# A change to a kernel

A Trainium2 kernel in raw Bass. Each change is traced through the code before it is run; then its result is given, and at the end why.

## The inputs

From the reference program:

~~~python
kernel_name = 'mk_xattn_seq_d2_seqx_r4_2575f5'
~~~

The reference program's inputs, by name, type and shape:

~~~text
x: float32 [16, 256, 512]
ctx_2048: float32 [16, 256, 512]
L0_xattn_theta_w: float32 [128, 256]
L0_xattn_theta_b: float32 [128]
L0_xattn_phi_w: float32 [128, 256]
L0_xattn_phi_b: float32 [128]
L0_xattn_g_w: float32 [128, 256]
L0_xattn_g_b: float32 [128]
L0_xattn_w_w: float32 [256, 128]
L0_xattn_w_b: float32 [256]
L0_xattn_bn_gamma: float32 [256]
L0_xattn_bn_beta: float32 [256]
L0_xattn_bn_mean: float32 [256]
L0_xattn_bn_var: float32 [256]
L1_xattn_Wq: float32 [32, 256]
L1_xattn_bq: float32 [32]
L1_xattn_Wk: float32 [32, 256]
L1_xattn_bk: float32 [32]
L1_xattn_Wv: float32 [256, 256]
L1_xattn_bv: float32 [256]
~~~

## The kernel

This version passes the check below. Lines that stand in the diff are not repeated here, as marked.

~~~python
from collections import namedtuple
from contextlib import ExitStack
import concourse.bass as bass
from concourse import mybir
P = 128
F32 = mybir.dt.float32
F32R = mybir.dt.float32r
ALU = mybir.AluOpType
ACT = mybir.ActivationFunctionType
AX_X = mybir.AxisListType.X
EPS = 1e-5
COL_THETA_B, COL_BQ, COL_BK, COL_BV, COL_WB, COL_GAMMA, COL_BETA, COL_MEAN, COL_VAR = 0, 1, 2, 3, 5, 7, 9, 11, 13
COLS = 15
class Batch(namedtuple("Batch", "pair parity")):
    def number(self):
        return self.pair * 2 + self.parity
    def plus(self, n):
        both = self.parity + n
        return Batch(self.pair + both // 2, both % 2)
def count(batch, per_batch, done):
    return batch.number() * per_batch + done
def xattn_kernel(nc, x, ctx, w_pgv, w_pack_a, w_pack_b, CI, D, out):
    B, C, N = x.shape
    A_COLS, B_COLS = w_pack_a.shape[1], w_pack_b.shape[1]
    CK, NT, REP = C // P, N // P, P // D
    PG = 2 * CI
    assert CI == P and N == 512 and PG + C == 512 and REP == NT and B % 2 == 0
    x_rows = x.rearrange("b (k p) n -> b p k n", p=P)
    ctx_rows = ctx.rearrange("b (k p) n -> b p k n", p=P)
    out_rows = out.rearrange("b (k p) n -> b k p n", p=P)
    with ExitStack() as stack:
        def sb(name, shape, dt=F32):
            return stack.enter_context(nc.sbuf_tensor(name, shape, dt))
        def ps(name):
            return stack.enter_context(nc.psum_tensor(name, [P, 512], F32))
        def sem(name):
            return stack.enter_context(nc.semaphore(name))
        s_ps = [ps(f"s_ps{j}") for j in range(NT)]
        pv_ps = [ps(f"pv_ps{c}") for c in range(CK)]
        ring_ps = [ps(f"ring_ps{r}") for r in range(2)]
        k_ps = pv_ps[0]
        q_ps, q_st_ps = s_ps[2], s_ps[3]
# ... lines 43 to 50 stand in the diff
            ends = [sum(widths[:n + 1]) for n in range(len(widths))]
            return [pack[:, end - width:end] for end, width in zip(ends, widths)]
        wk, bpg, ident, vec = views(pack_a, (CK * D, PG, P, COLS))
        wtheta_raw, ww_raw, wq = views(pack_b, (CK * CI, CK * CI, CK * D))
        wk, wq, wtheta_raw, ww_raw = (w.rearrange("p (k n) -> p k n", k=CK) for w in (wk, wq, wtheta_raw, ww_raw))
        pgv_raw = sb("pgv_raw", [P, CK, 512])
        pgv_wh = sb("pgv_wh", [P, CK, 512], F32R)
        pgv_wl = sb("pgv_wl", [P, CK, 512], F32R)
        wtheta_h = sb("wtheta_h", [P, CK, CI], F32R)
# ... lines 60 to 67 stand in the diff
        ctx_sb = [sb(f"ctx_sb{p}", [P, CK, N]) for p in range(2)]
        ctx_h = [sb(f"ctx_h{p}", [P, CK, N], F32R) for p in range(2)]
        ctx_l = [sb(f"ctx_l{p}", [P, CK, N], F32R) for p in range(2)]
        x_h = sb("x_h", [P, CK, N], F32R)
        x_l = sb("x_l", [P, CK, N], F32R)
        phig = sb("phig", [P, NT, PG])
        theta_h = sb("theta_h", [P, N], F32R)
        theta_l = sb("theta_l", [P, N], F32R)
        mt = sb("mt", [P, CI])
        t1_h = sb("t1_h", [P, C], F32R)
        t1_l = sb("t1_l", [P, C], F32R)
        x1 = [sb(f"x1_{p}", [P, CK, N]) for p in range(2)]
        v_h = [sb(f"v_h{p}", [P, NT, C], F32R) for p in range(2)]
# ... lines 81 to 91 stand in the diff
        pack_a_loaded, pack_b_loaded = sem("pack_a_loaded"), sem("pack_b_loaded")
        pgv_loaded = sem("pgv_loaded")
        ctx_loaded = [sem(f"ctx_loaded{p}") for p in range(2)]
        x_loaded = [sem(f"x_loaded{p}") for p in range(2)]
# ... lines 96 to 115 stand in the diff
            slot(Batch(-1, 1), True, False)
            slot(Batch(0, 0), True, True)
            slot(Batch(0, 1), True, True)
            with eng.Fori(1, B // 2 - 1) as pair:
                slot(Batch(pair, 0), True, True)
                slot(Batch(pair, 1), True, True)
            slot(Batch(B // 2 - 1, 0), True, True)
            slot(Batch(B // 2 - 1, 1), False, True)
        def is_at_least(batch, n):
            return batch.number() >= n if isinstance(batch.pair, int) else True
        def is_at_most(batch, n):
            return batch.number() <= n if isinstance(batch.pair, int) else n >= B - 3
        @block.sync
        def _(sp):
            sp.dma_start(ctx_sb[0][:], ctx_rows[0]).then_inc(ctx_loaded[0], 16)
            sp.dma_start(pack_a[:], w_pack_a).then_inc(pack_a_loaded, 16)
# ... lines 132 to 137 stand in the diff
                n, p = b.number(), b.parity
                if is_at_most(b, B - 3):
                    sp.wait_ge(ctx_h_done, count(b, 1, 1))
                    sp.wait_ge(ctx_l_done, count(b, 1, 1))
                    sp.wait_ge(k_ready, count(b, 1, 1))
# ... lines 143 to 152 stand in the diff
        def _(pool):
            def split_low(b):
                pool.wait_ge(ctx_h_done, count(b, 1, 1))
                nc.gpsimd.tensor_tensor(ctx_l[b.parity][:], ctx_sb[b.parity][:], ctx_h[b.parity][:].bitcast(F32),
                                        ALU.subtract).then_inc(ctx_l_done, 1)
# ... lines 158 to 176 stand in the diff
            act.dma_start(pgv_raw[:], w_pgv.rearrange("(k p) n -> p k n", p=P)).then_inc(pgv_loaded, 16)
            act.dma_start(pack_b[:], w_pack_b).then_inc(pack_b_loaded, 16)
            act.wait_ge(ctx_loaded[0], 16)
            nc.scalar.copy(ctx_h[0][:], ctx_sb[0][:]).then_inc(ctx_h_done, 1)
            act.wait_ge(pack_a_loaded, 16)
            act.wait_ge(bn_steps, 1)
# ... lines 183 to 189 stand in the diff
                                     bias=vec[:, COL_BK:COL_BK + 1]).then_inc(kh_saved, 1)
            def save_v_high(a, j):
                act.wait_ge(pgv_ready, count(a, NT, j + 1))
# ... lines 193 to 204 stand in the diff
                    save_k_high(a)
                if layer1:
                    exponential(b, 0)
                    exponential(b, 1)
                if layer0:
                    save_v_high(a, 0)
                if layer1:
                    exponential(b, 2)
# ... lines 213 to 243 stand in the diff
        def _(dve):
            def split_high(b):
                dve.wait_ge(ctx_loaded[b.parity], (b.pair + 1) * 16)
                nc.vector.tensor_copy(ctx_h[b.parity][:], ctx_sb[b.parity][:]).then_inc(ctx_h_done, 1)
            def split_x_high(a):
                dve.wait_ge(x_loaded[a.parity], (a.pair + 1) * 16)
                if is_at_least(a, 1):
                    dve.wait_ge(theta_ready, count(a.plus(-1), 1, 1))
                nc.vector.tensor_copy(x_h[:], x_sb[a.parity][:]).then_inc(x_h_done, 1)
            steps = [0]
            var, std, inv, sq, half, scale, diff, prod = (bn[:, k, :] for k in range(8))
            def step(instruction):
                steps[0] += 1
                instruction.then_inc(bn_steps, 1)
# ... lines 258 to 263 stand in the diff
            step(nc.vector.tensor_scalar(var, col(COL_VAR), EPS, None, ALU.add))
            dve.wait_ge(pgv_loaded, 16)
            nc.vector.tensor_copy(pgv_wh[:], pgv_raw[:]).then_inc(weights_split, 1)
            dve.wait_ge(weights_split, 1)
            nc.vector.tensor_tensor(pgv_wl[:], pgv_raw[:], pgv_wh[:].bitcast(F32), ALU.subtract).then_inc(weights_split, 1)
            split_x_high(Batch(0, 0))
            dve.wait_ge(pack_b_loaded, 16)
            nc.vector.tensor_copy(wtheta_h[:], wtheta_raw).then_inc(weights_split, 1)
            dve.wait_ge(weights_split, 3)
            nc.vector.tensor_tensor(wtheta_l[:], wtheta_raw, wtheta_h[:].bitcast(F32), ALU.subtract).then_inc(weights_split, 1)
            def batch_norm():
                dve.wait_ge(std_ready, 1)
                step(nc.vector.reciprocal(inv, std))
                step(nc.vector.tensor_tensor(sq, inv, inv, ALU.mult))
                step(nc.vector.tensor_tensor(half, sq, var, ALU.mult))
                step(nc.vector.tensor_scalar(half, half, -0.5, 1.5, ALU.mult, ALU.add))
                step(nc.vector.tensor_tensor(inv, inv, half, ALU.mult))
                step(nc.vector.tensor_tensor(scale, inv, col(COL_GAMMA), ALU.mult))
                for c in range(CK):
                    nc.vector.tensor_scalar(ww_scaled[:, c, :], ww_raw[:, c, :], scale[:, c:c + 1], 1.0 / N,
# ... lines 284 to 303 stand in the diff
                nc.vector.tensor_tensor(phig[:, j, :], src[:, 0:PG], bpg, ALU.add)
                nc.vector.tensor_tensor(v_l[a.parity][:, j, :], src[:, PG:], v_h[a.parity][:, j, :].bitcast(F32),
                                        ALU.subtract).then_inc(pgv_saved, 1)
            def save_low(high_saved, a, src, bias, high, low, saved):
                dve.wait_ge(high_saved, count(a, 1, 1))
# ... lines 309 to 388 stand in the diff
            pe.wait_ge(pack_a_loaded, 16)
            def transpose_ww():
                pe.wait_ge(ww_scaled_done, CK)
# ... lines 392 to 397 stand in the diff
                        last = nc.tensor.matmul(dst[j * D:(j + 1) * D, 0:P], w[:, kk, :], src[:, kk, j * P:(j + 1) * P],
                                                start=(kk == 0), stop=(kk == CK - 1), tile_position=(0, j * D))
                return last
# ... lines 401 to 407 stand in the diff
            def split_product(dst, pairs):
                terms = [(s[i], m[j]) for i, j in ((0, 0), (0, 1), (1, 0)) for s, m in pairs]
                for n, (stationary, moving) in enumerate(terms):
                    last = nc.tensor.matmul(dst, stationary, moving, start=(n == 0), stop=(n == len(terms) - 1))
                return last
# ... lines 413 to 419 stand in the diff
                if is_at_most(a, 0):
                    pe.wait_ge(sel_steps, SEL_STEPS)
                stack_parts("k", k_h, k_l, k_ps).then_inc(k_st_ready, 1)
            def project_pgv(a, j):
                p = a.parity
                if j == 0:
                    pe.wait_ge(ctx_l_done, count(a, 1, 1))
                if j >= 2:
                    pe.wait_ge(pgv_saved, count(a, NT, j - 1))
                elif is_at_least(a, 1):
                    pe.wait_ge(x1_saved, count(a.plus(-1), CK, j + 1))
                if is_at_most(a, 0):
                    pe.wait_ge(weights_split, 2)
                split_product(bank(a, f"pgv{j}")[:],
                              [((ctx_h[p][:, kk, j * P:(j + 1) * P], ctx_l[p][:, kk, j * P:(j + 1) * P]),
                                (pgv_wh[:, kk, :], pgv_wl[:, kk, :])) for kk in range(CK)]).then_inc(pgv_ready, 1)
            def project_theta(a):
                pe.wait_ge(x_l_done, count(a, 1, 1))
                pe.wait_ge(pgv_saved, count(a, NT, 3))
                if is_at_most(a, 0):
                    pe.wait_ge(weights_split, 4)
                split_product(bank(a, "theta")[:],
                              [((wtheta_h[:, kk, :], wtheta_l[:, kk, :]), (x_h[:, kk, :], x_l[:, kk, :]))
                               for kk in range(CK)]).then_inc(theta_ready, 1)
            def product_mt(a):
                pe.wait_ge(pgv_saved, count(a, NT, NT))
                for j in range(NT):
                    last = nc.tensor.matmul(bank(a, "mt")[:, 0:CI], phig[:, j, CI:PG], phig[:, j, 0:CI],
                                            start=(j == 0), stop=(j == NT - 1))
                last.then_inc(mt_ready, 1)
            def product_t1(a):
                pe.wait_ge(thetal_saved, count(a, 1, 1))
                pe.wait_ge(mt_saved, count(a, 1, 1))
                if is_at_most(a, 0):
                    pe.wait_ge(ww_saved, 1)
                nc.tensor.matmul(bank(a, "t1")[:, 0:C], mt[:], ww[:], start=True, stop=True).then_inc(t1_ready, 1)
            def product_wy(a, c):
                if c == 0:
                    pe.wait_ge(t1l_saved, count(a, 1, 1))
                cols = slice(c * P, (c + 1) * P)
                split_product(bank(a, f"wy{c}")[:],
                              [((t1_h[:, cols], t1_l[:, cols]), (theta_h[:], theta_l[:]))]).then_inc(wy_ready, 1)
            def project_q(a):
                pe.wait_ge(x1_saved, count(a, CK, CK))
# ... lines 464 to 470 stand in the diff
                stack_parts("q", q_h, q_l, q_st_ps).then_inc(q_st_ready, 1)
            def scores(b):
# ... lines 473 to 512 stand in the diff
                ahead = layer0 and is_at_least(b, 0) and not is_at_least(b, 1)
                if layer0 and not ahead:
                    project_k(a)
                if layer1:
                    scores(b)
                if layer0 and not ahead:
                    project_pgv(a, 0)
                if layer0:
                    project_pgv(a, 1)
# ... lines 522 to 540 stand in the diff
                if layer1:
                    attend(b, 1, range(0, 5))
                else:
                    project_k(a.plus(1))
                if layer0:
                    project_q(a)
                if layer1:
                    attend(b, 1, range(5, 9))
                else:
                    project_pgv(a.plus(1), 0)
# ... lines 551 to 557 stand in the diff
    cols = [theta_b.reshape(CI, 1), np.concatenate([bq] * (P // D)).reshape(P, 1),
            np.concatenate([bk] * (P // D)).reshape(P, 1)]
    cols += [v.reshape(C // P, P).T for v in over_c]
    return np.ascontiguousarray(np.concatenate(cols, axis=1))
def kernel(**inputs):
    import numpy as np
    import concourse.bacc as bacc
    from concourse.bass_utils import run_bass_kernel_spmd
    a = {k: np.asarray(v) for k, v in inputs.items()}
    B, C, N = a["x"].shape
    CI, D = a["L0_xattn_theta_w"].shape[0], a["L1_xattn_Wq"].shape[0]
    def rows_of(w):
        return w.reshape(C // P, P, -1).transpose(1, 0, 2).reshape(P, -1)
    vectors = pack_vectors(C, CI, D, a["L0_xattn_theta_b"], a["L1_xattn_bq"], a["L1_xattn_bk"],
                           [a["L1_xattn_bv"], a["L0_xattn_w_b"], a["L0_xattn_bn_gamma"],
                            a["L0_xattn_bn_beta"], a["L0_xattn_bn_mean"], a["L0_xattn_bn_var"]])
    b_pg = np.concatenate([a["L0_xattn_phi_b"], a["L0_xattn_g_b"]])
    arrays = {
        "x_dram": a["x"],
        "ctx_dram": a["ctx_2048"],
        "w_pgv_dram": np.concatenate([a["L0_xattn_phi_w"].T, a["L0_xattn_g_w"].T, a["L1_xattn_Wv"].T], axis=1),
        "w_pack_a_dram": np.concatenate([rows_of(a["L1_xattn_Wk"].T), np.broadcast_to(b_pg, (P, 2 * CI)),
                                         np.eye(P, dtype=np.float32), vectors], axis=1),
        "w_pack_b_dram": np.concatenate([rows_of(a["L0_xattn_theta_w"].T), rows_of(a["L0_xattn_w_w"]),
                                         rows_of(a["L1_xattn_Wq"].T)], axis=1),
    }
    arrays = {k: np.ascontiguousarray(v) for k, v in arrays.items()}
    nc = bacc.Bacc("TRN2", target_bir_lowering=False, num_devices=1)
    args = [nc.dram_tensor(k, v.shape, mybir.dt.from_np(v.dtype), kind="ExternalInput").ap() for k, v in arrays.items()]
    out = nc.dram_tensor("out_dram", (B, C, N), F32, kind="ExternalOutput").ap()
    xattn_kernel(nc, *args, CI, D, out)
    r = run_bass_kernel_spmd(nc, [arrays], core_ids=[0])
    return r.results[0]["out_dram"]
~~~

## The check

Each version is built for the chip and then run in the instruction-level simulator with its race detector on. The run must end, and the outputs must be finite and agree with the reference within bounds. A version can fail by a data race, a semaphore race, a deadlock, NaN or inf, wrong values, a read of memory that it has not written, or a refusal by the build. The simulator fills memory that was never written with NaN and refuses most reads of bytes that still belong to an earlier tile.

## Change 1, to the kernel above

~~~diff
--- before.py
+++ after.py
@@ -43,8 +43,6 @@
         RING = ["pgv0", "pgv1", "pgv2", "pgv3", "theta", "mt", "t1", "wy0", "wy1"]
         def bank(batch, item):
             return ring_ps[(batch.parity * len(RING) + RING.index(item)) % 2]
-        def pt_bank(i, last_batch):
-            return [ring_ps[0], ring_ps[1], s_ps[0], s_ps[1]][i] if last_batch else s_ps[i]
         pack_a = sb("pack_a", [P, A_COLS])
         pack_b = sb("pack_b", [P, B_COLS])
         def views(pack, widths):
@@ -60,8 +58,13 @@
         wtheta_l = sb("wtheta_l", [P, CK, CI], F32R)
         ww_scaled = sb("ww_scaled", [P, CK, CI])
         ww = sb("ww", [P, C])
-        stack_sel = {(w, part): sb(f"sel_{w}_{part}", [P, NT, REP, D], F32R) for w in "qk" for part in "hl"}
-        STACK_GROUPS = {("q", "h"): (0, 1), ("q", "l"): (2, 3), ("k", "h"): (0, 2), ("k", "l"): (1, 3)}
+        STACKED = 3 * D
+        ROWS = slice(STACKED, P)
+        stack_sel = {(w, part): sb(f"sel_{w}_{part}", [P, NT, 3, D], F32R) for w in "qk" for part in "hl"}
+        STACK_GROUPS = {("q", "h"): (0, 1), ("q", "l"): (2,), ("k", "h"): (0, 2), ("k", "l"): (1,)}
+        ident_r = sb("ident_r", [P, P], F32R)
+        rowinv_sel = sb("rowinv_sel", [P, P], F32R)
+        q_bias = sb("q_bias", [P, 1])
         bn = sb("bn", [P, 8, CK])
         bn_shift = sb("bn_shift", [P, CK])
         x_sb = [sb(f"x_sb{p}", [P, CK, N]) for p in range(2)]
@@ -81,11 +84,15 @@
         v_l = [sb(f"v_l{p}", [P, NT, C], F32R) for p in range(2)]
         k_h, k_l = sb("k_h", [P, P], F32R), sb("k_l", [P, P], F32R)
         q_h, q_l = sb("q_h", [P, P], F32R), sb("q_l", [P, P], F32R)
-        k_st, q_st = sb("k_st", [P, N], F32R), sb("q_st", [P, N], F32R)
+        k_st = [sb(f"k_st{p}", [P, N], F32R) for p in range(2)]
+        q_st = sb("q_st", [P, N], F32R)
         negmax = sb("negmax", [P, NT])
         rowsum = sb("rowsum", [P, NT])
         rowinv = sb("rowinv", [P, NT])
-        probs = sb("probs", [P, NT, N])
+        row_parts = sb("row_parts", [P, NT, P], F32R)
+        exp_sink = sb("exp_sink", [P, NT, N])
+        rowinv_all = sb("rowinv_all", [P, N])
+        pt = sb("pt", [P, NT, N])
         pt_h = sb("pt_h", [P, NT, N], F32R)
         pt_l = sb("pt_l", [P, NT, N], F32R)
         out_sb = [sb(f"out_sb{p}", [P, CK, N]) for p in range(2)]
@@ -96,20 +103,25 @@
         stored = [sem(f"stored{p}") for p in range(2)]
         bn_steps, std_ready = sem("bn_steps"), sem("std_ready")
         ww_scaled_done, ww_ready, ww_saved = sem("ww_scaled_done"), sem("ww_ready"), sem("ww_saved")
-        weights_split, sel_steps = sem("weights_split"), sem("sel_steps")
-        SEL_STEPS = 3 * len(stack_sel)
+        weights_split, sel_steps, rows_filled = sem("weights_split"), sem("sel_steps"), sem("rows_filled")
+        SEL_STEPS = len(stack_sel) + 1 + sum(len(groups) for groups in STACK_GROUPS.values()) + 1
+        q_bias_ready, q_bias_saved = sem("q_bias_ready"), sem("q_bias_saved")
         ctx_h_done, ctx_l_done = sem("ctx_h_done"), sem("ctx_l_done")
         x_h_done, x_l_done = sem("x_h_done"), sem("x_l_done")
         k_ready, pgv_ready, theta_ready, mt_ready = sem("k_ready"), sem("pgv_ready"), sem("theta_ready"), sem("mt_ready")
         t1_ready, wy_ready, q_ready = sem("t1_ready"), sem("wy_ready"), sem("q_ready")
         k_st_ready, q_st_ready = sem("k_st_ready"), sem("q_st_ready")
-        s_ready, pt_ready, pv_ready = sem("s_ready"), sem("pt_ready"), sem("pv_ready")
+        s_ready, rows_ready, st_ready, pv_ready = sem("s_ready"), sem("rows_ready"), sem("st_ready"), sem("pv_ready")
+        rowinv_ready = sem("rowinv_ready")
         kh_saved, vh_saved, thetah_saved, mt_saved = sem("kh_saved"), sem("vh_saved"), sem("thetah_saved"), sem("mt_saved")
-        t1h_saved, qh_saved, exp_done, probs_done_act = sem("t1h_saved"), sem("qh_saved"), sem("exp_done"), sem("probs_done_act")
+        t1h_saved, qh_saved, exp_done, pt_done = sem("t1h_saved"), sem("qh_saved"), sem("exp_done"), sem("pt_done")
         k_st_saved, q_st_saved = sem("k_st_saved"), sem("q_st_saved")
-        pth_saved = sem("pth_saved")
-        pgv_saved, x1_saved, negmax_done, rowinv_done = sem("pgv_saved"), sem("x1_saved"), sem("negmax_done"), sem("rowinv_done")
-        ptl_saved, out_saved, probs_done_dve = sem("ptl_saved"), sem("out_saved"), sem("probs_done_dve")
+        rows_saved, rowinv_saved = sem("rows_saved"), sem("rowinv_saved")
+        pgv_saved, x1_saved, negmax_done, row_steps = sem("pgv_saved"), sem("x1_saved"), sem("negmax_done"), sem("row_steps")
+        ROW_STEPS = 5
+        pth_saved, scaled_done = sem("pth_saved"), sem("scaled_done")
+        ptl_saved = [sem("ptl_saved_dve"), sem("ptl_saved_pool")]
+        out_saved = sem("out_saved")
         kl_saved, ql_saved, thetal_saved, t1l_saved = sem("kl_saved"), sem("ql_saved"), sem("thetal_saved"), sem("t1l_saved")
         block = stack.enter_context(nc.Block())
         def run_slots(eng, slot):
@@ -132,6 +144,9 @@
             sp.dma_start(x_sb[0][:], x_rows[0]).then_inc(x_loaded[0], 16)
             sp.dma_start(ctx_sb[1][:], ctx_rows[1]).then_inc(ctx_loaded[1], 16)
             sp.dma_start(x_sb[1][:], x_rows[1]).then_inc(x_loaded[1], 16)
+            def store(b, c):
+                sp.wait_ge(out_saved, count(b, CK, c + 1))
+                sp.dma_start(out_rows[b.number(), c], out_sb[b.parity][:, c, :]).then_inc(stored[b.parity], 16)
             def slot(b, layer0, layer1):
                 if not layer1:
                     return
@@ -143,10 +158,11 @@
                     sp.dma_start(ctx_sb[p][:], ctx_rows[n + 2]).then_inc(ctx_loaded[p], 16)
                     sp.wait_ge(x1_saved, count(b, CK, CK))
                     sp.dma_start(x_sb[p][:], x_rows[n + 2]).then_inc(x_loaded[p], 16)
-                for c in range(CK):
-                    sp.wait_ge(out_saved, count(b, CK, c + 1))
-                    sp.dma_start(out_rows[n, c], out_sb[p][:, c, :]).then_inc(stored[p], 16)
+                if is_at_least(b, 1):
+                    store(b.plus(-1), 1)
+                store(b, 0)
             run_slots(sp, slot)
+            store(Batch(B // 2 - 1, 1), 1)
             for p in range(2):
                 sp.wait_ge(stored[p], 16 * CK * (B // 2))
         @block.gpsimd
@@ -158,19 +174,39 @@
             def split_x(a):
                 pool.wait_ge(x_h_done, count(a, 1, 1))
                 nc.gpsimd.tensor_tensor(x_l[:], x_sb[a.parity][:], x_h[:].bitcast(F32), ALU.subtract).then_inc(x_l_done, 1)
-            for sel in stack_sel.values():
-                nc.gpsimd.memset(sel[:].bitcast(mybir.dt.uint32), 0).then_inc(sel_steps, 1)
-            pool.wait_ge(sel_steps, len(stack_sel))
+            steps = [0]
+            def step(instruction):
+                steps[0] += 1
+                instruction.then_inc(sel_steps, 1)
+            for tensor in (*stack_sel.values(), row_parts):
+                step(nc.gpsimd.memset(tensor[:].bitcast(F32), 0.0))
+            pool.wait_ge(sel_steps, steps[0])
             pool.wait_ge(pack_a_loaded, 16)
             for key, groups in STACK_GROUPS.items():
                 for g in groups:
-                    nc.gpsimd.tensor_copy(stack_sel[key][:, :, g, :],
-                                          ident.rearrange("p (j d) -> p j d", j=NT)).then_inc(sel_steps, 1)
+                    step(nc.gpsimd.tensor_copy(stack_sel[key][:, :, g, :], ident.rearrange("p (j d) -> p j d", j=NT)))
+            step(nc.gpsimd.tensor_copy(ident_r[:], ident))
+            assert steps[0] == SEL_STEPS
             split_x(Batch(0, 0))
+            def save_pt_low(b, i):
+                pool.wait_ge(pth_saved, count(b, NT, i + 1))
+                nc.gpsimd.tensor_tensor(pt_l[:, i, :], pt[:, i, :], pt_h[:, i, :].bitcast(F32),
+                                        ALU.subtract).then_inc(ptl_saved[1], 1)
+            def add_x1(b, c):
+                pool.wait_ge(scaled_done, count(b, CK, c + 1))
+                nc.gpsimd.tensor_tensor(out_sb[b.parity][:, c, :], out_sb[b.parity][:, c, :], x1[b.parity][:, c, :],
+                                        ALU.add).then_inc(out_saved, 1)
             def slot(b, layer0, layer1):
                 if is_at_most(b, B - 3):
                     split_low(b.plus(2))
+                if layer1:
+                    save_pt_low(b, 1)
+                    save_pt_low(b, 3)
+                if is_at_most(b, B - 3):
                     split_x(b.plus(2))
+                if layer1 and layer0:
+                    for c in range(CK):
+                        add_x1(b, c)
             run_slots(pool, slot)
         @block.scalar
         def _(act):
@@ -183,7 +219,7 @@
             nc.scalar.activation(bn[:, 1, :], bn[:, 0, :], ACT.Sqrt).then_inc(std_ready, 1)
             def save_stack(ready, a, src, dst, saved):
                 act.wait_ge(ready, count(a, 1, 1))
-                nc.scalar.copy(dst[:], src[:]).then_inc(saved, 1)
+                nc.scalar.copy(dst[0:STACKED], src[0:STACKED]).then_inc(saved, 1)
             def save_k_high(a):
                 act.wait_ge(k_ready, count(a, 1, 1))
                 nc.scalar.activation(k_h[:], k_ps[:, 0:P], ACT.Identity,
@@ -193,12 +229,14 @@
                 nc.scalar.copy(v_h[a.parity][:, j, :], bank(a, f"pgv{j}")[:, PG:]).then_inc(vh_saved, 1)
             def exponential(b, j):
                 act.wait_ge(negmax_done, count(b, NT, j + 1))
-                nc.scalar.activation(probs[:, j, :], s_ps[j][:], ACT.Exp, bias=negmax[:, j:j + 1],
+                nc.scalar.activation(exp_sink[:, j, :], s_ps[j][:], ACT.Exp, bias=negmax[:, j:j + 1],
                                      accum_out=rowsum[:, j:j + 1]).then_inc(exp_done, 1)
-            def normalise(b, j):
-                act.wait_ge(rowinv_done, count(b, 2, 2))
-                nc.scalar.activation(probs[:, j, :], probs[:, j, :], ACT.Copy,
-                                     scale=rowinv[:, j:j + 1]).then_inc(probs_done_act, 1)
+            def save_rows(b):
+                act.wait_ge(rows_ready, count(b, 1, 1))
+                nc.scalar.copy(q_st[ROWS], s_ps[0][ROWS]).then_inc(rows_saved, 1)
+            def transposed_exponential(b, i):
+                act.wait_ge(st_ready, count(b, NT, i + 1))
+                nc.scalar.activation(pt[:, i, :], s_ps[i][:], ACT.Exp).then_inc(pt_done, 1)
             def slot(b, layer0, layer1):
                 a = b.plus(1)
                 if layer0:
@@ -213,31 +251,33 @@
                     exponential(b, 3)
                 if layer0:
                     save_v_high(a, 1)
-                    save_stack(k_st_ready, a, k_ps, k_st, k_st_saved)
-                if layer1 and layer0:
-                    normalise(b, 2)
-                if layer0:
+                    save_stack(k_st_ready, a, k_ps, k_st[a.parity], k_st_saved)
                     save_v_high(a, 2)
-                if layer0:
                     save_v_high(a, 3)
-                if layer1 and layer0:
-                    normalise(b, 3)
+                if layer1:
+                    save_rows(b)
+                    transposed_exponential(b, 0)
+                    transposed_exponential(b, 1)
                 if layer0:
                     act.wait_ge(theta_ready, count(a, 1, 1))
                     nc.scalar.activation(theta_h[:], bank(a, "theta")[:], ACT.Identity,
                                          bias=vec[:, COL_THETA_B:COL_THETA_B + 1]).then_inc(thetah_saved, 1)
                 if layer1:
-                    for i in range(NT):
-                        act.wait_ge(pt_ready, count(b, NT, i + 1))
-                        nc.scalar.copy(pt_h[:, i, :], pt_bank(i, not layer0)[:]).then_inc(pth_saved, 1)
+                    transposed_exponential(b, 2)
+                    transposed_exponential(b, 3)
                 if layer0:
                     act.wait_ge(mt_ready, count(a, 1, 1))
                     nc.scalar.copy(mt[:], bank(a, "mt")[:, 0:CI]).then_inc(mt_saved, 1)
                     act.wait_ge(t1_ready, count(a, 1, 1))
                     nc.scalar.copy(t1_h[:], bank(a, "t1")[:, 0:C]).then_inc(t1h_saved, 1)
+                if layer1:
+                    act.wait_ge(rowinv_ready, count(b, 1, 1))
+                    nc.scalar.copy(rowinv_all[:], s_ps[0][:]).then_inc(rowinv_saved, 1)
+                if layer0:
+                    if is_at_most(a, 0):
+                        act.wait_ge(q_bias_saved, 1)
                     act.wait_ge(q_ready, count(a, 1, 1))
-                    nc.scalar.activation(q_h[:], q_ps[:, 0:P], ACT.Identity,
-                                         bias=vec[:, COL_BQ:COL_BQ + 1]).then_inc(qh_saved, 1)
+                    nc.scalar.activation(q_h[:], q_ps[:, 0:P], ACT.Identity, bias=q_bias[:]).then_inc(qh_saved, 1)
                     save_stack(q_st_ready, a, q_st_ps, q_st, q_st_saved)
             run_slots(act, slot)
         @block.vector
@@ -258,6 +298,19 @@
                 dve.wait_ge(bn_steps, steps[0])
             def col(c):
                 return vec[:, c:c + CK]
+            fills = [0]
+            def fill(tensor, value):
+                fills[0] += 1
+                nc.vector.memset(tensor.bitcast(F32), value).then_inc(rows_filled, 1)
+            fill(rowinv_sel[:], 0.0)
+            for p in range(2):
+                fill(k_st[p][ROWS], 0.0)
+            dve.wait_ge(rows_filled, fills[0])
+            for p in range(2):
+                fill(k_st[p][STACKED:STACKED + 2], 1.0)
+            fill(rowinv_sel[STACKED:STACKED + 4], 1.0)
+            dve.wait_ge(rows_filled, fills[0])
+            fill(rowinv_sel[STACKED:STACKED + 2], 0.0)
             dve.wait_ge(ctx_h_done, 1)
             nc.vector.tensor_tensor(ctx_l[0][:], ctx_sb[0][:], ctx_h[0][:].bitcast(F32), ALU.subtract).then_inc(ctx_l_done, 1)
             dve.wait_ge(pack_a_loaded, 16)
@@ -284,20 +337,33 @@
                                             ALU.mult, ALU.mult).then_inc(ww_scaled_done, 1)
                 step(nc.vector.tensor_tensor(diff, col(COL_WB), col(COL_MEAN), ALU.subtract))
                 step(nc.vector.tensor_tensor(prod, diff, scale, ALU.mult))
-                step(nc.vector.tensor_tensor(bn_shift[:], prod, col(COL_BETA), ALU.add))
+                step(nc.vector.tensor_tensor(prod, prod, col(COL_BETA), ALU.add))
+                step(nc.vector.tensor_tensor(bn_shift[:], prod, col(COL_BV), ALU.add))
             def save_ww():
                 dve.wait_ge(ww_ready, 1)
                 nc.vector.tensor_copy(ww[:], s_ps[1][:, 0:C]).then_inc(ww_saved, 1)
+            def save_q_bias():
+                dve.wait_ge(q_bias_ready, 1)
+                nc.vector.tensor_tensor(q_bias[:], vec[:, COL_BQ:COL_BQ + 1], s_ps[0][:, 0:1],
+                                        ALU.subtract).then_inc(q_bias_saved, 1)
             def row_max(b, j):
                 dve.wait_ge(s_ready, count(b, NT, j + 1))
                 nc.vector.tensor_reduce(negmax[:, j:j + 1], s_ps[j][:], AX_X, ALU.max, negate=True).then_inc(negmax_done, 1)
-            def row_inverse(b, h):
-                dve.wait_ge(exp_done, count(b, NT, 2 * h + 2))
-                nc.vector.reciprocal(rowinv[:, 2 * h:2 * h + 2], rowsum[:, 2 * h:2 * h + 2]).then_inc(rowinv_done, 1)
-            def normalise(b, j):
-                dve.wait_ge(rowinv_done, count(b, 2, j // 2 + 1))
-                nc.vector.tensor_scalar(probs[:, j, :], probs[:, j, :], rowinv[:, j:j + 1], None,
-                                        ALU.mult).then_inc(probs_done_dve, 1)
+            def row_step(instruction):
+                instruction.then_inc(row_steps, 1)
+            def split_negmax_high(b):
+                dve.wait_ge(negmax_done, count(b, NT, NT))
+                row_step(nc.vector.tensor_copy(row_parts[:, :, STACKED], negmax[:]))
+            def split_negmax_low(b):
+                dve.wait_ge(row_steps, count(b, ROW_STEPS, 1))
+                row_step(nc.vector.tensor_tensor(row_parts[:, :, STACKED + 1], negmax[:], row_parts[:, :, STACKED].bitcast(F32), ALU.subtract))
+            def row_inverse(b):
+                dve.wait_ge(exp_done, count(b, NT, NT))
+                row_step(nc.vector.reciprocal(rowinv[:], rowsum[:]))
+                dve.wait_ge(row_steps, count(b, ROW_STEPS, 3))
+                row_step(nc.vector.tensor_copy(row_parts[:, :, STACKED + 2], rowinv[:]))
+                dve.wait_ge(row_steps, count(b, ROW_STEPS, 4))
+                row_step(nc.vector.tensor_tensor(row_parts[:, :, STACKED + 3], rowinv[:], row_parts[:, :, STACKED + 2].bitcast(F32), ALU.subtract))
             def save_pgv(a, j):
                 src = bank(a, f"pgv{j}")
                 dve.wait_ge(vh_saved, count(a, NT, j + 1))
@@ -309,80 +375,89 @@
                 if bias is None:
                     nc.vector.tensor_tensor(low[:], src, high[:].bitcast(F32), ALU.subtract).then_inc(saved, 1)
                 else:
-                    nc.vector.scalar_tensor_tensor(low[:], src, vec[:, bias:bias + 1], high[:].bitcast(F32),
+                    nc.vector.scalar_tensor_tensor(low[:], src, bias, high[:].bitcast(F32),
                                                    ALU.add, ALU.subtract).then_inc(saved, 1)
             def save_x1(a, c):
                 dve.wait_ge(wy_ready, count(a, CK, c + 1))
                 if c == 0:
                     dve.wait_ge(x_loaded[a.parity], (a.pair + 1) * 16)
+                    if is_at_least(a, 2):
+                        dve.wait_ge(out_saved, count(a.plus(-2), CK, CK))
                 nc.vector.scalar_tensor_tensor(x1[a.parity][:, c, :], bank(a, f"wy{c}")[:], bn_shift[:, c:c + 1],
                                                x_sb[a.parity][:, c, :], ALU.add, ALU.add).then_inc(x1_saved, 1)
-            def save_out(b, c):
+            def scale_out(b, c):
                 dve.wait_ge(pv_ready, count(b, CK, c + 1))
-                if c == 0 and is_at_least(b, 2):
-                    dve.wait_ge(stored[b.parity], b.pair * (16 * CK))
-                nc.vector.scalar_tensor_tensor(out_sb[b.parity][:, c, :], pv_ps[c][:], vec[:, COL_BV + c:COL_BV + c + 1],
-                                               x1[b.parity][:, c, :], ALU.add, ALU.add).then_inc(out_saved, 1)
-            def save_pt_low(b, last_batch):
-                for i in range(NT):
-                    dve.wait_ge(pth_saved, count(b, NT, i + 1))
-                    nc.vector.tensor_tensor(pt_l[:, i, :], pt_bank(i, last_batch)[:], pt_h[:, i, :].bitcast(F32),
-                                            ALU.subtract).then_inc(ptl_saved, 1)
+                if c == 0:
+                    dve.wait_ge(rowinv_saved, count(b, 1, 1))
+                    if is_at_least(b, 2):
+                        dve.wait_ge(stored[b.parity], b.pair * (16 * CK))
+                nc.vector.tensor_tensor(out_sb[b.parity][:, c, :], pv_ps[c][:], rowinv_all[:],
+                                        ALU.mult).then_inc(scaled_done, 1)
+            def add_x1(b, c):
+                dve.wait_ge(scaled_done, count(b, CK, c + 1))
+                nc.vector.tensor_tensor(out_sb[b.parity][:, c, :], out_sb[b.parity][:, c, :], x1[b.parity][:, c, :],
+                                        ALU.add).then_inc(out_saved, 1)
+            def save_pt_high(b, i):
+                dve.wait_ge(pt_done, count(b, NT, i + 1))
+                nc.vector.tensor_copy(pt_h[:, i, :], pt[:, i, :]).then_inc(pth_saved, 1)
+            def save_pt_low(b, i):
+                dve.wait_ge(pth_saved, count(b, NT, i + 1))
+                nc.vector.tensor_tensor(pt_l[:, i, :], pt[:, i, :], pt_h[:, i, :].bitcast(F32),
+                                        ALU.subtract).then_inc(ptl_saved[0], 1)
             def slot(b, layer0, layer1):
                 a = b.plus(1)
+                if layer1 and is_at_most(b, B - 3):
+                    split_high(b.plus(2))
                 if layer1:
                     row_max(b, 0)
                 if layer0:
-                    save_low(kh_saved, a, k_ps[:, 0:P], COL_BK, k_h, k_l, kl_saved)
+                    save_low(kh_saved, a, k_ps[:, 0:P], vec[:, COL_BK:COL_BK + 1], k_h, k_l, kl_saved)
                 if layer1:
                     for j in range(1, NT):
                         row_max(b, j)
+                    split_negmax_high(b)
                 else:
                     batch_norm()
                 if layer0:
                     save_pgv(a, 0)
-                else:
-                    save_out(b.plus(-1), 1)
-                if layer1:
-                    row_inverse(b, 0)
-                    if not layer0:
-                        normalise(b, 0)
-                        normalise(b, 1)
-                    row_inverse(b, 1)
-                    if layer0:
-                        normalise(b, 0)
-                    else:
-                        normalise(b, 2)
-                        normalise(b, 3)
+                if layer1:
+                    split_negmax_low(b)
+                    row_inverse(b)
                 if layer0:
                     save_pgv(a, 1)
-                    if layer1:
-                        normalise(b, 1)
                     save_pgv(a, 2)
                     save_pgv(a, 3)
                 if not layer1:
                     save_ww()
-                if is_at_most(b, B - 3):
+                    save_q_bias()
                     split_high(b.plus(2))
-                if layer0:
-                    save_low(thetah_saved, a, bank(a, "theta")[:], COL_THETA_B, theta_h, theta_l, thetal_saved)
-                if layer1:
-                    save_pt_low(b, not layer0)
+                if layer1:
+                    save_pt_high(b, 0)
+                    save_pt_low(b, 0)
+                    save_pt_high(b, 1)
+                if layer0:
+                    save_low(thetah_saved, a, bank(a, "theta")[:], vec[:, COL_THETA_B:COL_THETA_B + 1], theta_h,
+                             theta_l, thetal_saved)
+                if layer1:
+                    save_pt_high(b, 2)
+                    save_pt_low(b, 2)
+                    save_pt_high(b, 3)
                 if layer0:
                     save_low(t1h_saved, a, bank(a, "t1")[:, 0:C], None, t1_h, t1_l, t1l_saved)
                 if is_at_most(b, B - 3):
                     split_x_high(b.plus(2))
+                if layer1:
+                    scale_out(b, 0)
                 if layer0:
                     for c in range(CK):
                         save_x1(a, c)
-                if layer1:
-                    save_out(b, 0)
-                if layer0:
-                    save_low(qh_saved, a, q_ps[:, 0:P], COL_BQ, q_h, q_l, ql_saved)
-                if layer1 and not is_at_most(b, B - 3) and layer0:
-                    pass
-                elif layer1:
-                    save_out(b, 1)
+                    save_low(qh_saved, a, q_ps[:, 0:P], q_bias[:], q_h, q_l, ql_saved)
+                else:
+                    add_x1(b, 0)
+                if layer1:
+                    scale_out(b, 1)
+                if not layer0:
+                    add_x1(b, 1)
             run_slots(dve, slot)
         @block.tensor
         def _(pe):
@@ -392,6 +467,14 @@
                 for c in range(CK):
                     last = nc.tensor.transpose(s_ps[1][:, c * P:(c + 1) * P], ww_scaled[:, c, :], ident)
                 last.then_inc(ww_ready, 1)
+            def project_v_bias():
+                pe.wait_ge(pack_b_loaded, 16)
+                for kk in range(CK):
+                    for j in range(NT):
+                        last = nc.tensor.matmul(s_ps[0][j * D:(j + 1) * D, 0:1], wq[:, kk, :],
+                                                vec[:, COL_BV + kk:COL_BV + kk + 1],
+                                                start=(kk == 0), stop=(kk == CK - 1), tile_position=(0, j * D))
+                last.then_inc(q_bias_ready, 1)
             def project_32(w, src, dst):
                 for kk in range(CK):
                     for j in range(NT):
@@ -401,7 +484,7 @@
             def stack_parts(which, high, low, dst):
                 for j in range(NT):
                     for part, src in (("h", high), ("l", low)):
-                        last = nc.tensor.matmul(dst[:, j * P:(j + 1) * P],
+                        last = nc.tensor.matmul(dst[0:STACKED, j * P:(j + 1) * P],
                                                 stack_sel[which, part][:, j].rearrange("p r d -> p (r d)"), src[:],
                                                 start=(part == "h"), stop=(part == "l"))
                 return last
@@ -413,7 +496,7 @@
             def project_k(a):
                 pe.wait_ge(ctx_loaded[a.parity], (a.pair + 1) * 16)
                 if is_at_least(a, 2):
-                    pe.wait_ge(out_saved, count(a.plus(-2), CK, 1))
+                    pe.wait_ge(scaled_done, count(a.plus(-2), CK, 1))
                 project_32(wk, ctx_sb[a.parity], k_ps).then_inc(k_ready, 1)
             def stack_k(a):
                 pe.wait_ge(kl_saved, count(a, 1, 1))
@@ -464,7 +547,7 @@
                 if is_at_most(a, 0):
                     pe.wait_ge(pack_b_loaded, 16)
                 if is_at_least(a, 1):
-                    pe.wait_ge(ptl_saved, count(a.plus(-1), NT, NT))
+                    pe.wait_ge(pt_done, count(a.plus(-1), NT, NT))
                 project_32(wq, x1[a.parity], q_ps).then_inc(q_ready, 1)
             def stack_q(a):
                 pe.wait_ge(ql_saved, count(a, 1, 1))
@@ -473,40 +556,40 @@
                 pe.wait_ge(q_st_saved, count(b, 1, 1))
                 pe.wait_ge(k_st_saved, count(b, 1, 1))
                 for j in range(NT):
-                    nc.tensor.matmul(s_ps[j][:], q_st[:, j * P:(j + 1) * P], k_st[:], start=True,
-                                     stop=True).then_inc(s_ready, 1)
-            def transpose_probs(b, last_batch):
-                def block(i, j):
-                    return nc.tensor.transpose(pt_bank(i, last_batch)[:, j * P:(j + 1) * P], probs[:, j, i * P:(i + 1) * P], ident)
-                if last_batch:
-                    for j in range(NT):
-                        pe.wait_ge(probs_done_dve, count(b, 2, j + 1))
-                        for i in range(NT):
-                            done = block(i, j)
-                            if j == NT - 1:
-                                done.then_inc(pt_ready, 1)
-                else:
-                    pe.wait_ge(probs_done_dve, count(b, 2, 2))
-                    pe.wait_ge(probs_done_act, count(b, 2, 2))
-                    for i in range(NT):
-                        for j in range(NT):
-                            done = block(i, j)
-                        done.then_inc(pt_ready, 1)
+                    nc.tensor.matmul(s_ps[j][:], q_st[0:STACKED, j * P:(j + 1) * P], k_st[b.parity][0:STACKED],
+                                     start=True, stop=True).then_inc(s_ready, 1)
+            def transpose_rows(b):
+                pe.wait_ge(row_steps, count(b, ROW_STEPS, ROW_STEPS))
+                for j in range(NT):
+                    last = nc.tensor.matmul(s_ps[0][:, j * P:(j + 1) * P], row_parts[:, j, :], ident_r[:], start=True, stop=True)
+                last.then_inc(rows_ready, 1)
+            def transposed_scores(b):
+                pe.wait_ge(rows_saved, count(b, 1, 1))
+                for i in range(NT):
+                    nc.tensor.matmul(s_ps[i][:], k_st[b.parity][:, i * P:(i + 1) * P], q_st[:],
+                                     start=True, stop=True).then_inc(st_ready, 1)
+            def spread_rowinv(b):
+                pe.wait_ge(pt_done, count(b, NT, 1))
+                nc.tensor.matmul(s_ps[0][:], rowinv_sel[:], q_st[:], start=True, stop=True).then_inc(rowinv_ready, 1)
+            HH, LH, HL = (v_h, pt_h), (v_l, pt_h), (v_h, pt_l)
+            ATTEND = [(0, HH), (0, LH), (0, HL), (1, HH), (1, LH), (2, HH), (2, LH), (1, HL), (2, HL),
+                      (3, HH), (3, LH), (3, HL)]
             def attend(b, c, steps):
                 p = b.parity
                 for step in steps:
-                    i, n = divmod(step, 3)
+                    i, (v, part) = ATTEND[step]
                     if step == 0:
                         if c == 0 and is_at_most(b, B - 2):
                             pe.wait_ge(k_st_saved, count(b.plus(1), 1, 1))
                         if is_at_least(b, 1):
-                            pe.wait_ge(out_saved, count(b.plus(-1), CK, c + 1))
-                    if c == 0 and n == 0:
-                        pe.wait_ge(ptl_saved, count(b, NT, i + 1))
-                    v, pt = ((v_h, pt_h), (v_h, pt_l), (v_l, pt_h))[n]
-                    last = nc.tensor.matmul(pv_ps[c][:], v[p][:, i, c * P:(c + 1) * P], pt[:, i, :],
-                                            start=(step == 0), stop=(step == 3 * NT - 1))
-                if 3 * NT - 1 in steps:
+                            pe.wait_ge(scaled_done, count(b.plus(-1), CK, c + 1))
+                    if c == 0 and part is pt_h and v is v_h:
+                        pe.wait_ge(pth_saved, count(b, NT, i + 1))
+                    if c == 0 and part is pt_l:
+                        pe.wait_ge(ptl_saved[i % 2], count(b, NT // 2, i // 2 + 1))
+                    last = nc.tensor.matmul(pv_ps[c][:], v[p][:, i, c * P:(c + 1) * P], part[:, i, :],
+                                            start=(step == 0), stop=(step == len(ATTEND) - 1))
+                if len(ATTEND) - 1 in steps:
                     last.then_inc(pv_ready, 1)
             def slot(b, layer0, layer1):
                 a = b.plus(1)
@@ -522,19 +605,24 @@
                     stack_k(a)
                     project_pgv(a, 2)
                     project_pgv(a, 3)
+                if layer1:
+                    transpose_rows(b)
+                if layer0:
                     project_theta(a)
                 if layer1:
-                    transpose_probs(b, not layer0)
-                if not layer1:
+                    transposed_scores(b)
+                else:
                     transpose_ww()
+                    project_v_bias()
                 if layer0:
                     product_mt(a)
                 if layer1:
-                    attend(b, 0, range(0, 3))
+                    attend(b, 0, range(0, 7))
                 if layer0:
                     product_t1(a)
                 if layer1:
-                    attend(b, 0, range(3, 3 * NT))
+                    attend(b, 0, range(7, len(ATTEND)))
+                    spread_rowinv(b)
                 if layer0:
                     product_wy(a, 0)
                     product_wy(a, 1)
@@ -551,7 +639,7 @@
                 if layer0:
                     stack_q(a)
                 if layer1:
-                    attend(b, 1, range(9, 3 * NT))
+                    attend(b, 1, range(9, len(ATTEND)))
             run_slots(pe, slot)
 def pack_vectors(C, CI, D, theta_b, bq, bk, over_c):
     import numpy as np
~~~

### Trace

1. Hunks in order.
- Drops `pt_bank`.
- `stack_sel` gets 3 groups. New: `STACKED` = 96 (D = 32 from `REP == NT` = 4), `ROWS` = 96:128, F32R `ident_r` and `rowinv_sel`, `q_bias`.
- `k_st` per parity. New: F32R `row_parts`, `exp_sink`, `rowinv_all`, `pt`.
- Semaphores: `SEL_STEPS` = 4+1+6+1 = 12, `ROW_STEPS` = 5, `ptl_saved` split in two.
- SP: the store of c=1 moves one slot later.
- Pool: selector memsets change from a `uint32` view to `bitcast(F32)`; adds `save_pt_low` (1, 3) and `add_x1`.
- ACT: stacks copy 96 partitions; `save_rows`, `transposed_exponential`, `rowinv_all` copy, `q_bias`.
- DVE: fills of `k_st[ROWS]` and `rowinv_sel`; `bv` joins `bn_shift`; row splits, `scale_out`, `save_pt_high`; new slot order.
- PE: `project_v_bias`, 96-row stacks and scores, `transpose_rows`, `transposed_scores`, `spread_rowinv`, `ATTEND`; waits move to `scaled_done` and `pt_done`.

2. Operand legality. The fills of row slices start at partition 96 with 32, 2, 4 and 2 partitions, a quadrant start. `save_rows` reads and writes 96:128. `scale_out` and `save_q_bias` take one PSUM input each. Pool touches SBUF only. The memsets `tensor[:].bitcast(F32)` write F32R tensors that PE reads as float32r; whether the build accepts an fp32-view producer there, the Trainium skill does not say. The question stays open without evidence of refusal.

3. Space per partition. Removed: `probs` 8192, selectors 4×512. Added: `exp_sink` 8192, `pt` 8192, `rowinv_all` 2048, `row_parts` 2048, second `k_st` 2048, `ident_r` 512, `rowinv_sel` 512, `q_bias` 4. Net about +13 KiB. With CK = 2 (PG = 256, C = 256): ctx trio 24, `x_sb`/`x_h`/`x_l` 16, pgv 12, `phig` 4, theta 4, `x1` 8, v 16, pt family 32, `out_sb` 8, the rest about 30 KiB. Some 155 KiB, far below 208.

4. Values. k·q over rows 0:96 gives hh, q_h·k_l, q_l·k_h. `k_st` rows 96, 97 are 1, rows 98:128 are 0; `q_st` rows 96, 97 hold negmax high and low, 98, 99 rowinv high and low, 100:128 zeros from the memset columns of `row_parts`. So `transposed_scores` is s − max, and `rowinv_sel` (ones on 98, 99 after the last fill) spreads rowinv. Softmax rows sum to 1, so `bv` in `x1` gives the right output, and `q_bias` = bq − Wq·bv cancels it in q. `project_v_bias` starts each j in its own quadrant at kk=0; the Trainium skill page "PSUM — Partial Sum Buffer" states groups in different quadrants of a bank are independent. The arithmetic holds.

5. First writes. `q_st[ROWS]` is written by `save_rows` before PE passes `rows_saved`. Does PE ever wait on `rows_filled`? It does not. The first two fill groups are closed by `dve.wait_ge(rows_filled, ...)` values 3 and 6, and PE later waits on DVE counts such as `weights_split`. The seventh fill, `rowinv_sel[STACKED:STACKED + 2]`, has no wait on value 7. Its reader `spread_rowinv(0)` follows many later DVE completions that PE has awaited (`kl_saved`, `row_steps` 5). The Trainium skill page "PSUM — Partial Sum Buffer" calls the VectorE queue strict FIFO, so this rests on in-order completion of one DVE pipe. `ident_r` is covered by `pe.wait_ge(sel_steps, SEL_STEPS)` in `stack_k(0)`, slot −1.

6. Counts. `row_steps` per batch: 1 high, 2 low, 3 reciprocal, 4, 5; PE waits 5, 10, … `ptl_saved[0]` gets i=0, 2 and `ptl_saved[1]` i=1, 3; waits `count(b, 2, i//2+1)` are 1, 1, 2, 2 for b=0. `out_saved` comes from Pool for b ≤ B−2 and DVE for B−1. Could DVE's increment overtake Pool's? DVE `add_x1(B-1, 0)` follows `scale_out(B-1, 0)`, behind `pv_ready`, behind `ptl_saved[1]` of B−1, which Pool issues after `add_x1(B-2, 1)`. That is Pool order; the increments fire at completion of whole instructions, each core running them in order. The `stored` wait for b=2 is 1×32: store(0,0) in slot 0, store(0,1) in slot 1, and store(2,0) needs `out_saved` 5, so only 32 is reachable. Final total 16×2×B/2 matches.

7. Bank `s_ps[0]`, batch b. Scores write; `row_max` then `exponential` (`negmax_done`); `transpose_rows` waits `row_steps` 5, which follows `exp_done` 4; `save_rows` behind `rows_ready`; `transposed_scores` behind `rows_saved`, which also covers banks 1 to 3 through `exp_done`; `spread_rowinv` behind `pt_done` 1; the `rowinv_all` copy behind `rowinv_ready`. Next `scores(b+1)` waits `q_st_saved`, whose ACT copy stands after the `rowinv_all` copy and after all four transposed exponentials. In slot −1, `save_q_bias` reads bank 0; ACT waits `q_bias_saved` before `q_h`, so `scores(0)` follows. `project_q` into bank 2 waits `pt_done` 4 of the prior batch, covering bank 3 too. Each pair is ordered.

8. SBUF reuse. `rowinv_all(b+1)` overwrite against `scale_out(b, 1)`: ACT follows `negmax_done(b+1)`, later on DVE. `pt(b+1)` against Pool's `save_pt_low(b, 3)`: PE waited `ptl_saved[1]` in attend c=0 step 11 before `st_ready(b+1)`. `pt_h`, `pt_l` against `attend(b, 1)`: `pt_done(b+1)` follows later matmuls, and the Trainium skill page "TensorE: Matmul & The Clock Gate" states matmuls end in program order. `row_parts(b+1)` follows `s_ready(b+1)`, after `transpose_rows(b)`. `q_st[0:96]` rewrite follows `q_st_ready(a)`, after `spread_rowinv(b)`. `k_st[a.parity]` was last read in slot a−2. `x1` against Pool: `dve.wait_ge(out_saved, count(a.plus(-2), CK, CK))`. `split_high(b+2)` now opens the slot: `ctx_h[p]` and `ctx_l[p]` were read by `project_pgv(b)`, which DVE passed through `vh_saved` in slot b−1 (for b=0, slot −1). `rowsum(b+1)` follows `negmax_done(b+1)`, after the reciprocal. All close.

9. Deadlock. `split_high(2)` in slot 0 needs `ctx_loaded[0]` 32; SP issues that load after `ctx_h_done`, `ctx_l_done`, `k_ready` ≥ 1, all met in slot −1. In slot b ≥ 1 SP must first finish `store(b-1, 0)`, needing Pool `add_x1(b-1, 0)`, needing `scale_out(b-1, 0)` and Pool's `split_x(b+1)`, both fed from DVE slot b−1. The ctx load precedes `store(b-1, 1)`. `project_k(b+1)` waits `scaled_done` of (b−1, 0), done. `project_pgv(a, 0)` needs `ctx_l_done(a)` from Pool slot a−2. In mid-slot: `attend` steps 0 to 6 need `pth_saved` 3, which DVE gives after `thetal_saved`, theta having been issued before. `product_t1` needs `mt_saved`, after ACT's exponentials. Steps 7 to 11 need `save_pt_high(b, 3)`, placed before the `t1h_saved` wait. ACT `rowinv_ready` follows `t1h`; `scale_out(b, 0)` precedes `save_x1`, and `spread_rowinv` precedes `product_wy`, which needs only `t1l_saved`. Pool `save_pt_low(b, 1)` follows `split_low(b+2)`, available at slot start. No cycle forms.

10. Weighing. No printed line gives a certain fault. Possible ones, by order met: a refusal over the fp32-view memsets of F32R operands (step 2), then the unwaited seventh fill (step 5). The riskiest new access is the fourfold reuse of `s_ps[0]`, closed by `pe.wait_ge(rows_saved, ...)`, `pe.wait_ge(pt_done, count(b, NT, 1))` and `q_st_saved`. The version is expected to pass.

Verdict before the run: it passes the check (chance of passing: 62 in 100).

### Result

The version passed the check.

## Why change 1 passed

A near version failed with a data race:

~~~text
RaceCondition: Serialization hazard (Pool instruction with Q7 core 6 writing SBUF partitions 96-111 then Pool instruction with Q7 core 0 writing SBUF partitions 96-111): the earlier instruction is Pool instruction #10 and engine Pool is only synchronized with Pool instructions through #4 when the current instruction issues; two Q7 cores both reading, or both writing, the same 16 SBUF partitions at the same time can corrupt data and hang the Pool engine (seen on trn2 hardware). Make the Pool engine wait for the earlier instruction's completion before it issues the current one.
Earlier instruction:
[cut]
~~~

From that version to this one (the hunks that bear on the fault; 2 others are left out):

~~~diff
--- before.py
+++ after.py
@@ -104,6 +104,6 @@
         bn_steps, std_ready = sem("bn_steps"), sem("std_ready")
         ww_scaled_done, ww_ready, ww_saved = sem("ww_scaled_done"), sem("ww_ready"), sem("ww_saved")
-        weights_split, sel_steps = sem("weights_split"), sem("sel_steps")
-        SEL_STEPS = len(stack_sel) + 8 + sum(len(groups) for groups in STACK_GROUPS.values()) + 1
+        weights_split, sel_steps, rows_filled = sem("weights_split"), sem("sel_steps"), sem("rows_filled")
+        SEL_STEPS = len(stack_sel) + 1 + sum(len(groups) for groups in STACK_GROUPS.values()) + 1
         q_bias_ready, q_bias_saved = sem("q_bias_ready"), sem("q_bias_saved")
         ctx_h_done, ctx_l_done = sem("ctx_h_done"), sem("ctx_l_done")
@@ -179,18 +179,7 @@
                 steps[0] += 1
                 instruction.then_inc(sel_steps, 1)
-            def fill(tensor, value=0.0):
-                step(nc.gpsimd.memset(tensor.bitcast(F32), value))
-            for sel in stack_sel.values():
-                fill(sel[:])
-            fill(row_parts[:])
-            fill(rowinv_sel[:])
-            for p in range(2):
-                fill(k_st[p][ROWS])
+            for tensor in (*stack_sel.values(), row_parts):
+                step(nc.gpsimd.memset(tensor[:].bitcast(F32), 0.0))
             pool.wait_ge(sel_steps, steps[0])
-            for p in range(2):
-                fill(k_st[p][STACKED:STACKED + 2], 1.0)
-            fill(rowinv_sel[STACKED:STACKED + 4], 1.0)
-            pool.wait_ge(sel_steps, steps[0])
-            fill(rowinv_sel[STACKED:STACKED + 2])
             pool.wait_ge(pack_a_loaded, 16)
             for key, groups in STACK_GROUPS.items():
@@ -310,4 +299,17 @@
             def col(c):
                 return vec[:, c:c + CK]
+            fills = [0]
+            def fill(tensor, value):
+                fills[0] += 1
+                nc.vector.memset(tensor.bitcast(F32), value).then_inc(rows_filled, 1)
+            fill(rowinv_sel[:], 0.0)
+            for p in range(2):
+                fill(k_st[p][ROWS], 0.0)
+            dve.wait_ge(rows_filled, fills[0])
+            for p in range(2):
+                fill(k_st[p][STACKED:STACKED + 2], 1.0)
+            fill(rowinv_sel[STACKED:STACKED + 4], 1.0)
+            dve.wait_ge(rows_filled, fills[0])
+            fill(rowinv_sel[STACKED:STACKED + 2], 0.0)
             dve.wait_ge(ctx_h_done, 1)
             nc.vector.tensor_tensor(ctx_l[0][:], ctx_sb[0][:], ctx_h[0][:].bitcast(F32), ALU.subtract).then_inc(ctx_l_done, 1)
~~~

The weakest place was the set-up fills on the new rows `STACKED` = 96 and up. In the near version Pool issued them, the first group back to back. By the order of that code, `fill(rowinv_sel[:])` starts at partition 0, so core 6 writes its partitions 96-111, while `fill(k_st[p][ROWS])` starts at 96, so core 0 writes 96-111. No wait stood between them: `pool.wait_ge(sel_steps, steps[0])` came only after the group. The message names this pattern, core 6 then core 0; which memsets form the pair is likely, not named.

The deciding rule comes from the message: two Q7 cores writing the same 16 partitions at once is a hazard, even in different tensors. The Trainium skill page "GPSIMD Engine Reference" agrees that consecutive Pool instructions are no barrier between cores.

In the passing version every Pool operand starts at partition 0, as in `nc.gpsimd.memset(tensor[:].bitcast(F32), 0.0)`, so each core keeps its own partitions. The fills that start at 96 are now `nc.vector.memset`, and overlapping ones are ordered by `dve.wait_ge(rows_filled, fills[0])` at 3 and 6. `SEL_STEPS` falls from 4+8+6+1 = 19 to 4+1+6+1 = 12, matching the steps left on Pool. Behaviour on the chip: not run.

The trace in hindsight. The forecast was right; steps 5 to 9 decided it. Step 2 said "Pool touches SBUF only" and never checked that each Pool operand starts at partition 0, which is what the near version's message turns on. Step 3's "the rest about 30 KiB" was not itemised, but the printed shapes add up to about that. The result settles both open doubts for the check only: the build accepts the `bitcast(F32)` memsets of F32R tensors, and the detector does not flag the unwaited seventh fill.

To carry over. When a change adds Pool instructions whose operand starts at a partition other than 0, count the Q7 cores from that start and compare with the other Pool instructions: if different cores both write, or both read, the same 16 partitions, even in different tensors, a completion wait or an explicit drain must stand between them.
